# A change to a kernel

A Trainium2 kernel in raw Bass. Each change is traced through the code before it is run; then its result is given, and at the end why.

## The inputs

From the reference program:

~~~python
kernel_name = 'mk_adaln_d2_jaxref_r8_8c3f34'
~~~

The reference program's inputs, by name, type and shape:

~~~text
L0_attn_x: float32 [1, 2048, 128]
L0_attn_Wq: float32 [128, 128]
L0_attn_bq: float32 [128]
L0_attn_Wk: float32 [128, 128]
L0_attn_bk: float32 [128]
L0_attn_Wv: float32 [128, 128]
L0_attn_bv: float32 [128]
L0_ffn_cn_w1: float32 [128, 128]
L0_ffn_cn_b1: float32 [128]
L0_ffn_cn_w2: float32 [128, 64]
L0_ffn_cn_b2: float32 [64]
L0_ffn_cn_w3: float32 [64, 32]
L0_ffn_cn_b3: float32 [32]
L0_ffn_cn_w4: float32 [32, 1]
L0_ffn_cn_b4: float32 [1]
L0_ffn_gc_w1: float32 [128, 64]
L0_ffn_gc_b1: float32 [64]
L0_ffn_gc_w2: float32 [64, 32]
L0_ffn_gc_b2: float32 [32]
L0_ffn_gc_w3: float32 [32, 1]
L0_ffn_gc_b3: float32 [1]
L0_ffn_adaptive_range: float32 [1]
L0_c: float32 [1, 128]
L0_wmod: float32 [128, 768]
L1_attn_W_qkv: float32 [128, 384]
L1_attn_b_qkv: float32 [384]
L1_attn_W_proj: float32 [128, 128]
L1_attn_b_proj: float32 [128]
L1_ffn_w_router: float32 [8, 128]
L1_ffn_w_fc: float32 [8, 64, 128]
L1_ffn_w_proj: float32 [8, 128, 64]
L1_c: float32 [1, 128]
L1_wmod: float32 [128, 768]
~~~

## The kernel

This version passes the check below. Parts that the changes do not touch are left out, as marked.

~~~python
from contextlib import ExitStack
import concourse.bass as bass
from concourse import mybir
P = 128
C = 512
TPC = C // P
ALU = mybir.AluOpType
ACT = mybir.ActivationFunctionType
AX = mybir.AxisListType
F32 = mybir.dt.float32
BF16 = mybir.dt.bfloat16
LN_EPS = 1e-5
# ... lines 13 to 21 left out
def build(nc, x, Wq, bq, Wk, bk, Wv, bv, cn_w1, cn_b1, cn_w2, cn_b2, cn_w3, cn_b3, cn_w4, cn_b4,
          gc_w1, gc_b1, gc_w2, gc_b2, gc_w3, gc_b3, adaptive_range, c0, wmod0,
          W_qkv, b_qkv, W_proj, b_proj, w_router, w_fc, w_proj, c1, wmod1, out):
    _, S, D = x.shape
    T = S // P
    G = S // C
    H2, H3 = cn_w2.shape[1], cn_w3.shape[1]
    assert D == P and H2 == 64 and H3 == 32 and T == 16
    SCALE0 = float(D) ** -0.5
    SCALE1 = float(HEAD_DIM_L1) ** -0.5
    with ExitStack() as ctx:
        def sb(name, shape, dt=F32):
            return ctx.enter_context(nc.sbuf_tensor(name, shape, dt))
        def sem(name):
            return ctx.enter_context(nc.semaphore(name))
# ... lines 37 to 39 left out
        qT = sb("qT", [P, S])
        kT = sb("kT", [P, S])
# ... lines 42 to 48 stand in the diff
        epsilon = sb("epsilon", [P, TPC])
        expert_sel = sb("expert_sel", [EXPERTS, TPC, 2, 64], BF16)
        tie_rank = sb("tie_rank", [P, T, EXPERTS])
# ... lines 52 to 57 stand in the diff
        tanh_c = sb("tanh_c", [P, 2])
# ... lines 59 to 64 stand in the diff
        gate_mag = sb("gate_mag", [P, 3, P])
        gate_row = sb("gate_row", [P, 3, P])
        gcol_sign = sb("gcol_sign", [P, 1])
        gcol_mag = sb("gcol_mag", [P, 1])
        gb0_col = sb("gb0_col", [P, 1])
# ... lines 70 to 116 left out
        mv = sb("mv", [P, 4 * T, 2])
        veps = sb("veps", [P, 4 * T])
# ... lines 119 to 127 stand in the diff
        rinv = sb("rinv", [P, T])
        scores = sb("scores", [P, 2, S])
# ... lines 130 to 132 left out
        mult = sb("mult", [P, S], BF16)
# ... lines 134 to 141 left out
        q1T = qT
        a1 = scores[:, 0, :].rearrange("p (r u t) -> p r u t", r=2, u=2)
        th = scores[:, 1, :].rearrange("p (r u t) -> p r u t", r=2, u=2)
# ... lines 145 to 147 left out
        a2 = sb("a2", [P, 2, C])
        a3 = sb("a3", [2 * H3, 2, C])
        warm = sb("warm", [P, 1])
        lg = sb("lg", [P, T, EXPERTS])
        lgmax = sb("lgmax", [P, T])
        ranked = sb("ranked", [P, T, EXPERTS])
# ... lines 154 to 162 stand in the diff
        b5 = ctx.enter_context(nc.psum_tensor("b5", [P, C], F32))
        b6 = ctx.enter_context(nc.psum_tensor("b6", [P, C], F32))
        b7 = ctx.enter_context(nc.psum_tensor("b7", [P, C], F32))
        bank = [sc4[:, i, :] for i in range(4)] + [b[:, :] for b in (b4, b5, b6, b7)]
# ... lines 167 to 185 stand in the diff
        wmoe_ready = sem("wmoe_ready")
        wvp_psum = sem("wvp_psum")
# ... lines 188 to 195 left out
        side_psum = sem("side_psum")
        side_ready = sem("side_ready")
        lnT_psum = sem("lnT_psum")
        lnT_ready = sem("lnT_ready")
# ... lines 200 to 202 left out
        score_psum = sem("score_psum")
        negmax_ready = sem("negmax_ready")
# ... lines 205 to 207 left out
        attn_psum = sem("attn_psum")
# ... lines 209 to 233 left out
        p1T_ready = sem("p1T_ready")
        attn1_psum = sem("attn1_psum")
# ... lines 236 to 248 left out
        def nchunks(i):
            return (i + TPC) // TPC
        def first_chunk(i):
            return sum(nchunks(j) for j in range(i))
        def width(i, c):
            return min(C, (i + 1) * P - c * C)
        SRING = 4
        REST = ((0, 3), (0, 4), (0, 5), (1, 0), (1, 1), (1, 3), (1, 4))
        KV_RING = (2, 3, 0, 1)
# ... lines 258 to 264 stand in the diff
        ONEHOT_PARTS = ((0, 8), (8, 12), (12, 16))
        def onehot_psum(h):
            a, b = ONEHOT_PARTS[h]
            at = (0, 0, 4 * P)[h]
            return oh_ps[min(h, 1)][0:EXPERTS, at:at + (b - a) * P]
# ... lines 270 to 275 stand in the diff
        out_t = out.rearrange("a (t p) d -> p (a t) d", p=P)
        def col(w):
            return w.rearrange("(p a) -> p a", a=1)
        block = ctx.enter_context(nc.Block())
# ... lines 280 to 292 stand in the diff
            for n in range(3):
                sp.dma_start(bqkv1[:, n:n + 1], col(b_qkv[n * P:(n + 1) * P])).then_inc(ld_l1, 16)
            sp.dma_start(wr_raw[:, :], w_router).then_inc(ld_moe, 16)
            for c in range(TPC):
                sp.dma_start(wfc_raw[:, c, :],
                             w_fc[2 * c:2 * c + 2, :, :].rearrange("u h d -> (u h) d")).then_inc(ld_moe, 16)
            sp.dma_start(wpr_raw[:, :, :], w_proj.rearrange("e d h -> d e h")).then_inc(ld_moe, 16)
            for dst, src in ((w1s[:, :], cn_w1), (w2s[:, :], cn_w2), (g1s[:, :], gc_w1), (g2s[:, :], gc_w2),
                             (g3s[:, :], gc_w3), (w4s[0:H3, :], cn_w4), (w4s[H3:2 * H3, :], cn_w4),
                             (cb1[:, :], col(cn_b1)), (cb2[0:H2, :], col(cn_b2)), (cb2[H2:P, :], col(cn_b2)),
                             (cb3[0:H3, :], col(cn_b3)), (cb3[H3:2 * H3, :], col(cn_b3)),
                             (cb4[:, :], cn_b4.partition_broadcast(P)), (gb1s[:, :], col(gc_b1)),
                             (gb2s[:, :], col(gc_b2)), (gb3s[:, :], gc_b3.partition_broadcast(P)),
                             (arange[:, :], adaptive_range.partition_broadcast(P))):
                sp.dma_start(dst, src).then_inc(ld_ffn0, 16)
            sp.wait_ge(consts_ready, 1)
            for u in range(2):
                sp.dma_start(w3s[u * H2:(u + 1) * H2, u * H3:(u + 1) * H3], cn_w3).then_inc(ld_ffn0, 16)
            for g in range(G):
                sp.wait_ge(out_ready, g + 1)
                sp.dma_start(out_t[:, g * TPC:(g + 1) * TPC, :],
                             xres[:, g * TPC:(g + 1) * TPC, :]).then_inc(stored, 16)
            sp.wait_ge(stored, 16 * G)
        FFN_LOADS = 19
# ... lines 317 to 323 stand in the diff
            pool.memset(epsilon[:, :], LN_EPS)
# ... lines 325 to 351 stand in the diff
                                   pattern=[[-1, 32]], channel_multiplier=1)
            pool.affine_select(out=expert_sel[:, :, :, :], in_=expert_sel[:, :, :, :],
                               compare_op=ALU.not_equal, fill=1.0, base=0,
                               pattern=[[-2, TPC], [-1, 2], [0, 64]],
                               channel_multiplier=1).then_inc(consts_ready, 1)
            pool.wait_ge(bias_row_ready, 1)
            for g in range(G):
                pool.wait_ge(norm_ready, g + 1)
                pool.tensor_tensor(xres[:, g * TPC:(g + 1) * TPC, :], xres[:, g * TPC:(g + 1) * TPC, :],
                                   add0_row[:, :].unsqueeze(1).to_broadcast([P, TPC, P]),
                                   ALU.add).then_inc(res_biased, 1)
# ... lines 363 to 367 left out
            for g in range(G):
                pool.wait_ge(norm_ready, 2 * G + g + 1)
                pool.tensor_tensor(xres[:, g * TPC:(g + 1) * TPC, :], xres[:, g * TPC:(g + 1) * TPC, :],
                                   add1_row[:, :].unsqueeze(1).to_broadcast([P, TPC, P]),
                                   ALU.add).then_inc(res_biased, 1)
# ... lines 373 to 376 left out
                place_query(j, u)
            def last_rstd(g):
# ... lines 379 to 385 stand in the diff
            place_query(0, 0)
            place_query(1, 1)
# ... lines 388 to 398 left out
            last_rstd(G - 1)
        @block.scalar
# ... lines 401 to 410 stand in the diff
            nc.scalar.activation(wqkvT0[:, 0:2, :], bank[0].rearrange("p (n e) -> p n e", n=4)[:, 0:2, :],
                                 ACT.Copy).then_inc(w0T_ready, 1)
            def affine(dst, g, src, layer, shift, scale):
                return nc.scalar.activation(dst[:, g * C:(g + 1) * C], src, ACT.Identity,
                                            bias=modc[:, layer, shift:shift + 1],
                                            scale=modp[:, layer, scale:scale + 1])
            def fetch_side(j):
                act.wait_ge(side_psum, j + 1)
                g, what, src = j // 4, j % 4, side_bank(j)
                if j >= QKV_JOBS:
                    ins = affine(yT, j - QKV_JOBS, src, 0, 3, 4)
                elif what == 0:
                    ins = affine(hT, g, src, 0, 0, 1)
# ... lines 424 to 453 stand in the diff
            def gelu1(r, cyc):
                for u in range(2):
                    act.wait_ge(h1_psum[r], cyc * 2 + (u + 1))
                    nc.scalar.activation(a1[:, r, u, :], bank[2 * r + u], ACT.Gelu, bias=cb1[:, :])\
                  .then_inc(h1_ready[r], 1)
            def gelu2(r, cyc):
                act.wait_ge(h2_psum[r], cyc + 1)
                nc.scalar.activation(a2[:, r, :], bank[4 + r], ACT.Gelu, bias=cb2[:, :]).then_inc(h2_ready[r], 1)
            def gelu3(r, cyc):
                act.wait_ge(h3_psum[r], cyc + 1)
                nc.scalar.activation(a3[:, r, :], bank[4 + r][0:2 * H3, :], ACT.Gelu, bias=cb3[:, :])\
# ... lines 465 to 476 left out
            nc.scalar.activation(g_a1[:, :], bank[5][0:H2, 0:1], ACT.Gelu, bias=gb1s[:, :]).then_inc(gc_ready, 1)
            act.wait_ge(gc_psum, 2)
            nc.scalar.activation(g_a2[:, :], bank[5][0:H3, 0:1], ACT.Gelu, bias=gb2s[:, :]).then_inc(gc_ready, 1)
# ... lines 480 to 497 left out
            def fetch_feature_major(dst, g, src, n):
                nc.scalar.activation(dst[:, g * C:(g + 1) * C], src, ACT.Identity,
                                     bias=bqkv1[:, n:n + 1]).then_inc(kv_ready, 1)
            job = 0
            for g in range(G):
                act.wait_ge(lnT_psum, g + 1)
                affine(hT, g, bank[6 + g % 2], 1, 0, 1).then_inc(lnT_ready, 1)
                for what in range(3 if g == 0 else 2):
                    src = bank[KV_RING[job % 4]]
# ... lines 507 to 510 left out
                    elif what == 1:
                        nc.scalar.activation(v[:, g * TPC:(g + 1) * TPC, :],
                                             src.rearrange("p (t e) -> p t e", t=TPC), ACT.Copy).then_inc(kv_ready, 1)
# ... lines 514 to 518 left out
            def fetch_scores(j, u, c):
                act.wait_ge(s1_psum, j * G + (c + 1))
                nc.scalar.activation(scores[:, u, c * C:(c + 1) * C], bank[c], ACT.Copy).then_inc(s1_ready, 1)
            def sign_scores(j, u):
                act.wait_ge(s1_ready, j * G + G)
                nc.scalar.activation(sign[:, u, 0, :], scores[:, u, :], ACT.Sign, bias=edge_bias[:, 0:1],
                                     scale=SCALE1)
                nc.scalar.activation(sign[:, u, 1, :], scores[:, u, :], ACT.Sign, bias=edge_bias[:, 1:2],
                                     scale=SCALE1).then_inc(signs_ready, 1)
            def attend_act(j, u, scores_too):
                act.wait_ge(bands_done, j + 1)
# ... lines 530 to 541 stand in the diff
                    fetch_scores(j, j, c)
                    if j == 1 and c < G - 1:
# ... lines 544 to 548 left out
            def last_affine(g):
                act.wait_ge(lnT_psum, G + g + 1)
                affine(hT, g, LAST_LN_BANK[g], 1, 3, 4).then_inc(lnT_ready, 1)
# ... lines 552 to 561 left out
            def fetch_onehot(h):
                a, b = ONEHOT_PARTS[h]
                act.wait_ge(ohT_psum, h + 1)
                nc.scalar.activation(ohT[:, a * P:b * P], onehot_psum(h), ACT.Copy).then_inc(ohT_ready, 1)
            for n in range(G * TPC):
                act.wait_ge(fc_psum, n + 1)
                nc.scalar.activation(relu_h[:, n % 2, :], bank[FC_BANK[n % 2]], ACT.Relu).then_inc(relu_ready, 1)
# ... lines 569 to 579 left out
        def _(dve):
            links = [0]
            def link(ins):
                links[0] += 1
                ins.then_inc(dve_chain, 1)
                dve.wait_ge(dve_chain, links[0])
            def nrm_free(n):
                if n < G:
                    dve.wait_ge(side_psum, 4 * n + 1)
                elif n < 2 * G:
                    dve.wait_ge(side_psum, QKV_JOBS + n - G + 1)
                else:
                    dve.wait_ge(lnT_psum, n - 2 * G + 1)
            def ln_stats(n, g):
                for t in range(TPC):
                    last = nc.vector.bn_stats(st[:, n * TPC + t, :], xres[:, g * TPC + t, :])
                link(last)
# ... lines 597 to 599 left out
            def ln_norm(n, g):
                dve.wait_ge(rstd_ready, n + 1)
                if n >= G:
                    nrm_free(n - G)
                for t in range(TPC):
                    k = n * TPC + t
                    last = nc.vector.tensor_scalar(nrm[:, n % G, t, :], xres[:, g * TPC + t, :],
                                                   mv[:, k, 0:1], rstd[:, k:k + 1], ALU.subtract, ALU.mult)
# ... lines 608 to 613 stand in the diff
                                                in1=c_col[:, :], op0=ALU.add, op1=ALU.mult))
            for n in range(2):
# ... lines 616 to 624 stand in the diff
                                                    op0=ALU.add, op1=ALU.mult))
                link(nc.vector.tensor_scalar(mag, mag, GATE_FLOOR, None, ALU.max))
                last = nc.vector.scalar_tensor_tensor(out=out, in0=sgn, scalar=-1.0, in1=mag,
                                                      op0=ALU.add, op1=ALU.mult)
                if done is None:
# ... lines 630 to 659 stand in the diff
                nc.vector.tensor_scalar(g3b[:, :], ones[0:H3, :], g3s[:, :], None, ALU.mult)
                nc.vector.tensor_scalar(cb4h[:, :], cb4[:, :], 0.5, None, ALU.mult)
                nc.vector.tensor_scalar(gb3h[:, :], gb3s[:, :], 0.5, None, ALU.mult)
                nc.vector.tensor_scalar(cpl_b[:, :], arange[:, :], 0.3, None, ALU.mult)
                dve.wait_ge(ld_l1, 96)
                nc.vector.tensor_scalar(bv1_b[:, :], ones[:, :], bqkv1[:, 2:3], None, ALU.mult)\
                  .then_inc(ffn_w_ready, 1)
            def later_weights():
# ... lines 668 to 671 left out
                nc.vector.tensor_tensor(wpr[:, :, :], bank[1].rearrange("p (c e) -> p c e", c=TPC),
                                        gate_row[:, 2, :].unsqueeze(1).to_broadcast([P, TPC, P]), ALU.mult)\
                  .then_inc(wmoe_ready, 1)
            def row_max(i):
# ... lines 676 to 691 stand in the diff
                dve.wait_ge(pT_psum, q + 1)
                nc.vector.tensor_copy(pT[:, q % 2, 0:n, :],
                                      bank[5 + q % 2][:, 0:n * P].rearrange("p (t q) -> p t q", t=n))\
                  .then_inc(pT_ready, 1)
            def context_part(k):
                dve.wait_ge(side_ready, QKV_JOBS + k + 1)
# ... lines 698 to 712 stand in the diff
                    later_weights()
                    for k in range(G - 1):
                        context_part(k)
# ... lines 716 to 723 stand in the diff
                                               in1=xres[:, i, :], op0=ALU.mult, op1=ALU.add).then_inc(attn_added, 1)
                if i % TPC == TPC - 1:
                    dve.wait_ge(attn_added, i + 1)
                    ln_stats(G + i // TPC, i // TPC)
            ln_norm(2 * G - 1, G - 1)
# ... lines 729 to 731 left out
            link(nc.vector.reduce_sum(ctx_sum[:, :], ctx_parts[:, :], AX.X))
            nc.vector.tensor_scalar(ctx_mean[:, :], ctx_sum[:, :], 1.0 / S, None, ALU.mult).then_inc(ctx_ready, 1)
            dve.wait_ge(wvp_psum, 1)
            nc.vector.tensor_tensor(wvp1[:, :], bank[4][:, 0:P], gate_row[:, 1, :], ALU.mult)
# ... lines 736 to 742 left out
            base = links[0]
            dve.wait_ge(tw_ready, G)
            def coupling(r, u, cyc):
                dve.wait_ge(th_ready[r], cyc * 2 + (u + 1))
                nc.vector.tensor_scalar(cpl[:, r, u, :], th[:, r, u, :], cpl_b[:, :], cpl_a[:, :],
                                        ALU.mult, ALU.add).then_inc(dve_chain, 1)
            def couple(r, cyc, at):
                for u in range(2):
# ... lines 751 to 755 left out
                    nc.vector.tensor_tensor(loss[:, r, u, :], cpl[:, r, u, :], ys, ALU.mult).then_inc(dve_chain, 1)
                    dve.wait_ge(dve_chain, at + (2 * u + 2))
                    nc.vector.tensor_tensor(ys, ys, gain[:, r, u, :], ALU.add).then_inc(y_ready[r], 1)
# ... lines 759 to 785 left out
            def bands(j, u, at, i=None, t=None):
# ... lines 787 to 802 left out
                nc.vector.tensor_scalar(band_sum[:, 1, :], band[:, 2, :], BAND_STEPS[2], BAND_BASE,
                                        ALU.mult, ALU.add).then_inc(dve_chain, 1)
# ... lines 805 to 823 left out
            def add_attention(i, u, t):
                dve.wait_ge(attn1_psum, i + 1)
                nc.vector.scalar_tensor_tensor(out=attended[:, t, :], in0=bank[6][:, 0:P], scalar=rinv1[:, u:u + 1],
                                               in1=xres[:, bass.ds(i, 1), :].rearrange("p a d -> p (a d)"),
                                               op0=ALU.mult, op1=ALU.add).then_inc(attn1_added, 1)
# ... lines 829 to 838 left out
            base = links[0]
# ... lines 840 to 891 left out
            for g in range(G):
                for c in range(TPC):
# ... lines 894 to 898 left out
                    nc.vector.tensor_tensor(picked[:, n % 2, :], lrelu2[:, n % 2, :], bank[PICK_BANK[n % 2]], ALU.mult)\
# ... lines 900 to 906 left out
        def _(pe):
            mm = nc.tensor.matmul
            tr = nc.tensor.transpose
            def mod_column(dst, n, j):
# ... lines 911 to 926 stand in the diff
                    last = tr(dst[:, t * P:(t + 1) * P], nrm[:, n % G, t, :], ident[:, :])
                return last
            def side_job(j):
                if j > 4:
                    pe.wait_ge(side_ready, j)
                g, what, dst = j // 4, j % 4, side_bank(j)
                if j >= QKV_JOBS:
                    last = ln_transpose(G + j - QKV_JOBS, dst)
                elif what == 0:
                    last = ln_transpose(g, dst)
                elif what == 3:
                    for t in range(TPC):
                        last = mm(dst[:, t * P:(t + 1) * P], hT[:, g * C + t * P:g * C + (t + 1) * P],
                                  wqkvT0[:, 2, :], start=True, stop=True)
                else:
# ... lines 942 to 953 stand in the diff
                mod_row(bank[7][:, 2 * P:3 * P], 1, 5).then_inc(mod_psum, 1)
            def score_chunks(i):
                for c in range(nchunks(i)):
                    q = first_chunk(i) + c
# ... lines 958 to 965 stand in the diff
                if q >= 2:
# ... lines 967 to 979 stand in the diff
                    k = c * TPC + b
                    last = mm(bank[7][:, 0:P], pT[:, q % 2, b, :], v[:, k, :], start=(k == 0), stop=(k == i))
                if c == nchunks(i) - 1:
                    last.then_inc(attn_psum, 1)
            def later_weights():
                pe.wait_ge(ld_l1, 96)
                pe.wait_ge(ld_moe, 96)
                for c in range(TPC):
                    tr(bank[0][:, c * P:(c + 1) * P], wfc_raw[:, c, :], ident[:, :])
                    tr(bank[1][:, c * P:(c + 1) * P],
                       wpr_raw[:, 2 * c:2 * c + 2, :].rearrange("p u h -> p (u h)"), ident[:, :])
# ... lines 991 to 1005 stand in the diff
                    weigh_values(i, c)
# ... lines 1007 to 1010 left out
            def layer1(r, cyc):
                for u in range(2):
                    k = chunk_of(r, u)
                    pe.wait_ge(y_ready[r], cyc * 2 + (u + 1))
                    mm(bank[2 * r + u], w1s[:, :], yT[:, k * C:(k + 1) * C], start=True, stop=True).then_inc(h1_psum[r], 1)
            def twisted(k):
                mm(bank[TWIST_BANK[k]], twist[:, :], yT[:, k * C:(k + 1) * C], start=True, stop=True)\
# ... lines 1018 to 1024 left out
            pe.wait_ge(side_ready, QKV_JOBS + G)
# ... lines 1026 to 1028 left out
            mm(bank[4][:, P:2 * P], bv1_b[:, :], wproj1[:, :], start=True, stop=True).then_inc(wvp_psum, 1)
            pe.wait_ge(ctx_ready, 1)
            mm(bank[5][0:H2, 0:1], g1s[:, :], ctx_mean[:, :], start=True, stop=True).then_inc(gc_psum, 1)
# ... lines 1032 to 1036 left out
            def layer3(r, cyc):
                pe.wait_ge(h2_ready[r], cyc + 1)
                mm(bank[4 + r][0:2 * H3, :], w3s[:, :], a2[:, r, :], start=True, stop=True).then_inc(h3_psum[r], 1)
# ... lines 1040 to 1045 left out
            mm(bank[5][0:H3, 0:1], g2s[:, :], g_a1[:, :], start=True, stop=True).then_inc(gc_psum, 1)
            pe.wait_ge(gc_ready, 2)
            mm(bank[5][:, 0:1], g3b[:, :], g_a2[:, :], start=True, stop=True).then_inc(gc_psum, 1)
# ... lines 1049 to 1061 left out
            def output(g):
                r, u = 1 - g // 2, g % 2
                pe.wait_ge(gain_ready, g + 1)
                for t in range(TPC):
                    dst = bank[FFN_OUT_BANK[g]][:, t * P:(t + 1) * P]
# ... lines 1067 to 1080 left out
            for g in range(G):
# ... lines 1082 to 1084 left out
                if g >= 2:
                    pe.wait_ge(lnT_ready, g - 1)
# ... lines 1087 to 1089 left out
                pe.wait_ge(lnT_ready, g + 1)
                for what in range(3 if g == 0 else 2):
                    dst = bank[KV_RING[job % 4]]
# ... lines 1093 to 1095 left out
                    if what == 1:
                        for t in range(TPC):
                            last = mm(dst[:, t * P:(t + 1) * P], hT[:, g * C + t * P:g * C + (t + 1) * P],
                                      wvp1[:, :], start=True, stop=True)
                    else:
                        last = features(dst, g, 1 if what == 0 else 0)
                    last.then_inc(kv_psum, 1)
            def score_tile(j, u, first=False):
                pe.wait_ge(q1_ready, j + 1)
                for c in range(G):
                    if not first:
                        pe.wait_ge(s1_ready, (j - 1) * G + (c + 1))
                    mm(bank[c], qbuf[:, u, :], kT[:, c * C:(c + 1) * C], start=True, stop=True).then_inc(s1_psum, 1)
# ... lines 1109 to 1133 stand in the diff
                features(bank[(4, 5, 7)[g - 1]], g, 0).then_inc(kv_psum, 1)
            score_tile(1, 1)
            for u in range(2):
                score_tile(2 + u, u)
                attend(u, u, first=(u == 0))
            with pe.Fori(1, T // 2 - 2) as pair:
                for u in range(2):
                    score_tile(pair * 2 + (2 + u), u)
                    attend(pair * 2 + u, u)
# ... lines 1143 to 1153 stand in the diff
                    k = g * TPC + t
                    last = mm(bank[LOGIT_BANK][:, k * EXPERTS:(k + 1) * EXPERTS], hT[:, k * P:(k + 1) * P], wrT[:, :],
                              start=True, stop=True)
                return last
            def expand(n):
                g, c = n // TPC, n % TPC
                mm(bank[FC_BANK[n % 2]], wfcT[:, c, :], hT[:, g * C:(g + 1) * C], start=True, stop=True).then_inc(fc_psum, 1)
            def pick(n):
                g, c = n // TPC, n % TPC
                mm(bank[PICK_BANK[n % 2]], expert_sel[:, c, :, :].rearrange("p u h -> p (u h)"),
                   ohT[:, g * C:(g + 1) * C], start=True, stop=True).then_inc(mask_psum, 1)
# ... lines 1165 to 1180 left out
            ln_transpose(4 * G - 2, LAST_LN_BANK[2]).then_inc(lnT_psum, 1)
# ... lines 1182 to 1191 left out
            pe.wait_ge(p1T_ready, G * T)
            for n in range(G * TPC):
# ... lines 1194 to 1201 left out
                if n == 2:
                    ln_transpose(4 * G - 1, LAST_LN_BANK[3]).then_inc(lnT_psum, 1)
# ... lines 1204 to 1229 left out
~~~

## The check

Each version is built for the chip and then run in the instruction-level simulator with its race detector on. The run must end, and the outputs must be finite and agree with the reference within bounds. A version can fail by a data race, a semaphore race, a deadlock, NaN or inf, wrong values, a read of memory that it has not written, or a refusal by the build. The simulator fills memory that was never written with NaN and refuses most reads of bytes that still belong to an earlier tile. The race detector takes semaphore waits and drains, with what follows from them, as order. Queue order serves between TensorE's matmuls and transposes, except in the row-tile case below; on another engine it does not order a compute instruction's write after an earlier compute instruction's read, whatever the distance. It also counts as data races, when nothing orders them, two engines on one PSUM bank and 32-partition quadrant, reads included; two matmuls from different row tiles of one tiling mode into one bank and quadrant; and two Pool instructions in which different Q7 cores both read or both write the same 16 partitions, the cores being counted from each operand's start partition. A wait on an engine's compute instruction covers its earlier compute instructions. Most reads of SBUF or PSUM bytes last written under another tensor's name are refused, padding included.

## Change 1, to the kernel above

~~~diff
--- before.py
+++ after.py
@@ -42,7 +42,7 @@
         v = sb("v", [P, T, D])
         ident = sb("ident", [P, P])
         identb = sb("identb", [P, P], BF16)
-        causal = sb("causal", [P, P])
+        causal = sb("causal", [P, P], BF16)
         twist = sb("twist", [P, P])
         ones = sb("ones", [P, P])
         neghalf = sb("neghalf", [P, TPC])
@@ -52,6 +52,7 @@
         wqkv0_raw = sb("wqkv0_raw", [P, 3, P])
         wqkvT0 = sb("wqkvT0", [P, 3, P])
         bqk0 = sb("bqk0", [P, 2])
+        bq0_scaled = sb("bq0_scaled", [P, 1])
         wvT0_raw = sb("wvT0_raw", [P, P])
         bv_row = sb("bv_row", [P, P])
         c_col = sb("c_col", [P, 2])
@@ -59,6 +60,7 @@
         silu_col = sb("silu_col", [P, 2])
         silu_b = sb("silu_b", [P, 2, P])
         wmod = sb("wmod", [P, 2, 6 * P])
+        mod_raw = sb("mod_raw", [P, 3, P])
         modc = sb("modc", [P, 2, 6])
         modp = sb("modp", [P, 2, 6])
         gate_sign = sb("gate_sign", [P, 3, P])
@@ -119,9 +121,8 @@
         rstd = sb("rstd", [P, 4 * T])
         nrm = sb("nrm", [P, G, TPC, P])
         probs = sb("probs", [P, 2, S])
-        pT = sb("pT", [P, 2, TPC, P])
+        pT = sb("pT", [P, 4, TPC, P])
         mx = sb("mx", [P, T, G])
-        mrow = sb("mrow", [P, T])
         negmax = sb("negmax", [P, T])
         rs = sb("rs", [P, T, G])
         rsum = sb("rsum", [P, T])
@@ -154,9 +155,10 @@
         best = sb("best", [P, T])
         onehot = sb("onehot", [P, T, EXPERTS], BF16)
         ohT = sb("ohT", [EXPERTS, S], BF16)
-        relu_h = sb("relu_h", [P, 2, C])
-        lrelu2 = sb("lrelu2", [P, 2, C])
-        picked = sb("picked", [P, 2, C])
+        relu_h = scores[:, 0, 0:2 * C].rearrange("p (r t) -> p r t", r=2)
+        lrelu2 = scores[:, 0, 2 * C:4 * C].rearrange("p (r t) -> p r t", r=2)
+        picked = scores[:, 1, 0:2 * C].rearrange("p (r t) -> p r t", r=2)
+        probs0 = [probs[:, 0, :], probs[:, 1, :], scores[:, 0, :]]
         act2 = probs[:, :, :].rearrange("p b (c t) -> p b c t", c=TPC)
         sc4 = ctx.enter_context(nc.psum_tensor("sc4", [P, 4, C], F32))
         b4 = ctx.enter_context(nc.psum_tensor("b4", [P, C], F32))
@@ -167,19 +169,22 @@
         oh_ps = [bank[0].bitcast(BF16), b6[:, :].bitcast(BF16)]
         ld_x = [sem(f"ld_x{g}") for g in range(G)]
         ld_attn0 = sem("ld_attn0")
+        ld_bias0 = sem("ld_bias0")
         ld_c = sem("ld_c")
-        ld_wmod = [sem(f"ld_wmod{n}") for n in range(2)]
+        ld_wmod = [sem(f"ld_wmod{n}") for n in range(3)]
         ld_ffn0 = sem("ld_ffn0")
         ld_l1 = sem("ld_l1")
         ld_moe = sem("ld_moe")
         pool_chain = sem("pool_chain")
         ident_ready = sem("ident_ready")
+        causal_ready = sem("causal_ready")
         consts_ready = sem("consts_ready")
         tanh_c_ready = sem("tanh_c_ready")
         silu_ready = sem("silu_ready")
         w0T_psum = sem("w0T_psum")
         w0T_ready = sem("w0T_ready")
         mod_psum = sem("mod_psum")
+        mod_fetched = sem("mod_fetched")
         mod_ready = sem("mod_ready")
         w1T_psum = sem("w1T_psum")
         wv1T_ready = sem("wv1T_ready")
@@ -258,7 +263,8 @@
         KV_JOBS = 2 * G + 1
         TWIST_BANK = (6, 0, 1, 7)
         FFN_OUT_BANK = (0, 1, 4, 5)
-        LAST_LN_BANK = [bank[b] for b in (7, 7, 0, 7)]
+        TURN_BANK = (4, 5, 7, 4)
+        LAST_LN_BANK = [bank[b] for b in (5, 7, 0, 7)]
         LOGIT_BANK = 1
         FC_BANK = (2, 3)
         PICK_BANK = (5, 0)
@@ -270,6 +276,11 @@
         QKV_JOBS = 4 * G
         def chunk_of(r, u):
             return 2 * (1 - r) + u
+        def tiles_ahead(i):
+            if i + 2 < 2 * TPC:
+                return [i + 2]
+            return [i + 1] if 2 * TPC <= i + 1 < T else []
+        SIDE_STEPS = QKV_JOBS + G - 1 - 5
         def side_bank(j):
             return bank[4 + j] if j < 4 else bank[4]
         x_t = x.rearrange("a (t p) d -> p (a t) d", p=P)
@@ -280,13 +291,15 @@
         @block.sync
         def _(sp):
             sp.dma_start(xres[:, 0:TPC, :], x_t[:, 0:TPC, :]).then_inc(ld_x[0], 16)
-            sp.dma_start(wmod[:, 0, :], wmod0).then_inc(ld_wmod[0], 16)
+            sp.dma_start(wmod[:, 0, 0:3 * P], wmod0[:, 0:3 * P]).then_inc(ld_wmod[0], 16)
             for n, w in enumerate((Wq, Wk, Wv)):
                 sp.dma_start(wqkv0_raw[:, n, :], w).then_inc(ld_attn0, 16)
-            sp.dma_start(wmod[:, 1, :], wmod1).then_inc(ld_wmod[1], 16)
             for g in range(1, G):
                 sp.dma_start(xres[:, g * TPC:(g + 1) * TPC, :],
                              x_t[:, g * TPC:(g + 1) * TPC, :]).then_inc(ld_x[g], 16)
+                if g == 1:
+                    sp.dma_start(wmod[:, 0, 3 * P:6 * P], wmod0[:, 3 * P:6 * P]).then_inc(ld_wmod[1], 16)
+                    sp.dma_start(wmod[:, 1, :], wmod1).then_inc(ld_wmod[2], 16)
             sp.dma_start(wqkv1[:, :, :], W_qkv.rearrange("d (n e) -> d n e", n=3)).then_inc(ld_l1, 16)
             sp.dma_start(wproj1[:, :], W_proj).then_inc(ld_l1, 16)
             sp.dma_start(bproj_row[:, :], b_proj.partition_broadcast(P)).then_inc(ld_l1, 16)
@@ -317,7 +330,6 @@
         @block.gpsimd
         def _(pool):
             pool.memset(ident[:, :], 0.0)
-            pool.memset(causal[:, :], 0.0)
             pool.memset(ones[:, :], 1.0)
             pool.memset(edge_bias[:, 0:1], -BAND_EDGES[2])
             pool.memset(edge_bias[:, 1:2], -BAND_EDGES[3])
@@ -325,27 +337,29 @@
             pool.memset(neghalf[:, :], -0.5).then_inc(pool_chain, 1)
             pool.wait_ge(pool_chain, 1)
             pool.affine_select(out=ident[:, :], in_=ident[:, :], compare_op=ALU.not_equal, fill=1.0,
+                               base=0, pattern=[[-1, P]], channel_multiplier=1).then_inc(ident_ready, 1)
+            pool.memset(causal[:, :], 0.0)
+            pool.memset(identb[:, :], 0.0).then_inc(pool_chain, 1)
+            pool.wait_ge(pool_chain, 2)
+            pool.affine_select(out=identb[:, :], in_=identb[:, :], compare_op=ALU.not_equal, fill=1.0,
                                base=0, pattern=[[-1, P]], channel_multiplier=1)
             pool.affine_select(out=causal[:, :], in_=causal[:, :], compare_op=ALU.is_ge, fill=MASKED,
-                               base=0, pattern=[[-1, P]], channel_multiplier=1).then_inc(ident_ready, 1)
+                               base=0, pattern=[[-1, P]], channel_multiplier=1).then_inc(causal_ready, 1)
             def ln_rstd(ph, g):
                 n = ph * G + g
                 s = slice(n * TPC, (n + 1) * TPC)
                 pool.wait_ge(stats_ready, n + 1)
                 pool.tensor_scalar(veps[:, s], mv[:, s, 1], LN_EPS, None, ALU.add).then_inc(pool_chain, 1)
-                pool.wait_ge(pool_chain, n + (2 if ph == 0 else 3))
+                pool.wait_ge(pool_chain, n + (3 if ph == 0 else 4))
                 pool.tensor_tensor(rstd[:, s], veps[:, s], neghalf[:, :], ALU.pow).then_inc(rstd_ready, 1)
             for g in range(G):
                 ln_rstd(0, g)
             pool.memset(w3s[:, :], 0.0)
-            pool.memset(identb[:, :], 0.0)
             pool.memset(twist[:, :], 0.0)
             for e in range(EXPERTS):
                 pool.memset(tie_rank[:, :, e:e + 1], float(EXPERTS - e))
             pool.memset(expert_sel[:, :, :, :], 0.0).then_inc(pool_chain, 1)
-            pool.wait_ge(pool_chain, 2 + G)
-            pool.affine_select(out=identb[:, :], in_=identb[:, :], compare_op=ALU.not_equal, fill=1.0,
-                               base=0, pattern=[[-1, P]], channel_multiplier=1)
+            pool.wait_ge(pool_chain, 3 + G)
             for j0, src, sgn in ((0, 64, 1.0), (32, 96, -1.0), (64, 0, -1.0), (96, 32, 1.0)):
                 pool.affine_select(out=twist[:, j0:j0 + 32], in_=twist[:, j0:j0 + 32],
                                    compare_op=ALU.not_equal, fill=sgn, base=-src,
@@ -379,7 +393,7 @@
                 s = slice(3 * T, 3 * T + TPC)
                 pool.wait_ge(stats_ready, g + (3 * G + 1))
                 pool.tensor_tensor(veps[:, s], mv[:, s, 1], epsilon[:, :], ALU.add).then_inc(pool_chain, 1)
-                pool.wait_ge(pool_chain, g + (3 * G + 3))
+                pool.wait_ge(pool_chain, g + (3 * G + 4))
                 pool.tensor_tensor(rstd[:, s], veps[:, s], neghalf[:, :], ALU.pow).then_inc(rstd_ready, 1)
                 pool.tensor_copy(xres[:, bass.ds(g * TPC, TPC), :], attended[:, :, :]).then_inc(res_biased, 1)
             pool.wait_ge(kv_ready, 3)
@@ -401,10 +415,11 @@
         def _(act):
             act.dma_start(c_col[:, 0:1], c0.rearrange("a p -> p a")).then_inc(ld_c, 16)
             act.dma_start(c_col[:, 1:2], c1.rearrange("a p -> p a")).then_inc(ld_c, 16)
-            act.dma_start(bqk0[:, 0:1], col(bq)).then_inc(ld_attn0, 16)
-            act.dma_start(bqk0[:, 1:2], col(bk)).then_inc(ld_attn0, 16)
-            act.dma_start(bv_row[:, :], bv.partition_broadcast(P)).then_inc(ld_attn0, 16)
+            act.dma_start(bqk0[:, 0:1], col(bq)).then_inc(ld_bias0, 16)
+            act.dma_start(bqk0[:, 1:2], col(bk)).then_inc(ld_bias0, 16)
+            act.dma_start(bv_row[:, :], bv.partition_broadcast(P)).then_inc(ld_bias0, 16)
             act.wait_ge(ident_ready, 1)
+            nc.scalar.activation(warm[:, :], ones[:, 0:1], ACT.Tanh)
             act.wait_ge(ld_c, 32)
             nc.scalar.activation(tanh_c[:, :], c_col[:, :], ACT.Tanh, scale=0.5).then_inc(tanh_c_ready, 1)
             act.wait_ge(w0T_psum, 1)
@@ -424,30 +439,38 @@
                 elif what == 3:
                     ins = nc.scalar.activation(v[:, g * TPC:(g + 1) * TPC, :],
                                                src.rearrange("p (t e) -> p t e", t=TPC), ACT.Copy)
+                elif what == 1:
+                    ins = nc.scalar.activation(qT[:, g * C:(g + 1) * C], src, ACT.Identity,
+                                               bias=bq0_scaled[:, :], scale=SCALE0)
                 else:
-                    ins = nc.scalar.activation((qT, kT)[what - 1][:, g * C:(g + 1) * C], src, ACT.Identity,
-                                               bias=bqk0[:, what - 1:what])
+                    ins = nc.scalar.activation(kT[:, g * C:(g + 1) * C], src, ACT.Identity, bias=bqk0[:, 1:2])
                 ins.then_inc(side_ready, 1)
             act.wait_ge(mod_ready, 1)
             for j in range(4):
                 fetch_side(j)
             def exp_tile(i):
                 act.wait_ge(negmax_ready, i + 1)
-                if i >= 2:
-                    act.wait_ge(attn_psum, i - 1)
+                if i >= 3:
+                    act.wait_ge(attn_psum, i - 2)
                 for c in range(nchunks(i)):
                     w = width(i, c)
-                    nc.scalar.activation(probs[:, i % 2, c * C:c * C + w],
+                    nc.scalar.activation(probs0[i % 3][:, c * C:c * C + w],
                                          bank[(first_chunk(i) + c) % SRING][:, 0:w], ACT.Exp,
-                                         bias=negmax[:, i:i + 1], scale=SCALE0,
+                                         bias=negmax[:, i:i + 1],
                                          accum_out=rs[:, i, c:c + 1]).then_inc(exp_done, 1)
             exp_tile(0)
-            for i in range(T):
-                if i == T - 4:
-                    act.wait_ge(mod_ready, 2)
-                if i < T - 1:
-                    fetch_side(4 + i)
-                    exp_tile(i + 1)
+            exp_tile(1)
+            fetch_side(4)
+            act.wait_ge(mod_psum, 2)
+            nc.scalar.activation(mod_raw[:, :, :], bank[7][:, 0:3 * P].rearrange("p (n e) -> p n e", n=3), ACT.Copy)\
+              .then_inc(mod_fetched, 1)
+            for i in range(T - 1):
+                if i == 2:
+                    act.wait_ge(mod_ready, 3)
+                if i < SIDE_STEPS:
+                    fetch_side(5 + i)
+                for j in tiles_ahead(i):
+                    exp_tile(j)
             def fetch_twisted(k):
                 act.wait_ge(tw_psum, k + 1)
                 nc.scalar.activation(vT[:, k * C:(k + 1) * C], bank[TWIST_BANK[k]], ACT.Copy).then_inc(tw_ready, 1)
@@ -530,12 +553,15 @@
                 nc.scalar.activation(probs[:, u, :], probs[:, u, :], ACT.Exp, bias=negmax1[:, u:u + 1],
                                      scale=BAND_UNIT * SCALE1, accum_out=rsum1[:, u:u + 1]).then_inc(exp1_done, 1)
                 for c in range(G):
-                    if scores_too:
-                        fetch_scores(j + 2, u, c)
+                    if scores_too and c in (0, 2):
+                        fetch_scores(j + 2, u, c // 2)
+                    if scores_too and c == G - 1:
+                        fetch_scores(j + 2, u, 2)
                     act.wait_ge(p1T_psum, j * G + (c + 1))
-                    nc.scalar.activation(pT[:, c % 2, :, :], bank[4 + c % 2].rearrange("p (t q) -> p t q", t=TPC),
+                    nc.scalar.activation(pT[:, c, :, :], bank[TURN_BANK[c]].rearrange("p (t q) -> p t q", t=TPC),
                                          ACT.Copy).then_inc(p1T_ready, 1)
                 if scores_too:
+                    fetch_scores(j + 2, u, G - 1)
                     sign_scores(j + 2, u)
             for j in range(2):
                 for c in range(G):
@@ -608,6 +634,7 @@
                 last.then_inc(norm_ready, 1)
             dve.wait_ge(ld_x[0], 16)
             ln_stats(0, 0)
+            ln_norm(0, 0)
             dve.wait_ge(tanh_c_ready, 1)
             dve.wait_ge(ident_ready, 1)
             link(nc.vector.scalar_tensor_tensor(out=silu_col[:, :], in0=tanh_c[:, :], scalar=1.0,
@@ -616,9 +643,6 @@
                 last = nc.vector.tensor_scalar(silu_b[:, n, :], ones[:, :], silu_col[:, n:n + 1], 0.5,
                                                ALU.mult, ALU.mult)
             last.then_inc(silu_ready, 1)
-            dve.wait_ge(w0T_ready, 1)
-            link(nc.vector.tensor_copy(wvT0_raw[:, :], bank[0][:, 2 * P:3 * P]))
-            ln_norm(0, 0)
             def gate(out, sgn, mag, src, done=None):
                 link(nc.vector.tensor_scalar(sgn, src, 0.0, 2.0, ALU.is_ge, ALU.mult))
                 link(nc.vector.scalar_tensor_tensor(out=mag, in0=sgn, scalar=-1.0, in1=src,
@@ -630,30 +654,33 @@
                     link(last)
                 else:
                     last.then_inc(done, 1)
+            dve.wait_ge(ld_bias0, 48)
+            nc.vector.tensor_scalar(bq0_scaled[:, :], bqk0[:, 0:1], SCALE0, None, ALU.mult)
             dve.wait_ge(mod_psum, 1)
             nc.vector.tensor_copy(modc[:, 0, 0:2], bank[1][:, 0:2])
-            nc.vector.tensor_scalar(modp[:, 0, 0:2], bank[1][:, 0:2], 1.0, None, ALU.add)
+            nc.vector.tensor_scalar(modp[:, 0, 0:2], bank[1][:, 0:2], 1.0, None, ALU.add).then_inc(mod_ready, 1)
+            dve.wait_ge(w0T_ready, 1)
+            link(nc.vector.tensor_copy(wvT0_raw[:, :], bank[0][:, 2 * P:3 * P]))
             gate(gate_row[:, 0, :], gate_sign[:, 0, :], gate_mag[:, 0, :], bank[2][:, 0:P])
             nc.vector.tensor_tensor(wqkvT0[:, 2, :], wvT0_raw[:, :], gate_row[:, 0, :], ALU.mult)\
               .then_inc(mod_ready, 1)
             for g in range(1, G):
                 dve.wait_ge(ld_x[g], 16)
                 ln_stats(g, g)
-            dve.wait_ge(ld_attn0, 96)
             nc.vector.tensor_tensor(add0_row[:, :], bv_row[:, :], gate_row[:, 0, :], ALU.mult)\
               .then_inc(bias_row_ready, 1)
             for g in range(1, G):
                 ln_norm(g, g)
             def other_modulation():
-                dve.wait_ge(mod_psum, 2)
+                dve.wait_ge(mod_fetched, 1)
                 for dst, one in ((modc, 0.0), (modp, 1.0)):
-                    nc.vector.tensor_scalar(dst[:, 0, 3:6], bank[7][:, 0:3], one, None, ALU.add)
-                    nc.vector.tensor_scalar(dst[:, 1, 0:2], bank[7][:, 3:5], one, None, ALU.add)
-                    nc.vector.tensor_scalar(dst[:, 1, 3:5], bank[7][:, 5:7], one, None, ALU.add)
-                gate(gb0_col[:, :], gcol_sign[:, :], gcol_mag[:, :], bank[7][:, 2:3])
+                    nc.vector.tensor_scalar(dst[:, 0, 3:6], mod_raw[:, 0, 0:3], one, None, ALU.add)
+                    nc.vector.tensor_scalar(dst[:, 1, 0:2], mod_raw[:, 0, 3:5], one, None, ALU.add)
+                    nc.vector.tensor_scalar(dst[:, 1, 3:5], mod_raw[:, 0, 5:7], one, None, ALU.add)
+                gate(gb0_col[:, :], gcol_sign[:, :], gcol_mag[:, :], mod_raw[:, 0, 2:3])
                 nc.vector.tensor_scalar(gb0_diag[:, :], ident[:, :], gb0_col[:, :], None, ALU.mult)
                 gate(gate_row[:, 1:3, :], gate_sign[:, 1:3, :], gate_mag[:, 1:3, :],
-                     bank[7][:, P:3 * P].rearrange("p (n e) -> p n e", n=2), mod_ready)
+                     mod_raw[:, 1:3, :], mod_ready)
             def net_weights():
                 dve.wait_ge(ld_ffn0, 16 * FFN_LOADS)
                 nc.vector.tensor_scalar(w4b[:, :], ones[0:2 * H3, :], w4s[:, :], None, ALU.mult)
@@ -676,16 +703,13 @@
                 n = nchunks(i)
                 for c in range(n):
                     q = first_chunk(i) + c
-                    w = width(i, c)
                     dve.wait_ge(score_psum, q + 1)
-                    s = bank[q % SRING]
-                    if c == n - 1:
-                        link(nc.vector.tensor_tensor(s[:, w - P:w], s[:, w - P:w], causal[:, :], ALU.add))
-                    last = nc.vector.reduce_max(mx[:, i, c:c + 1], s[:, 0:w], AX.X)
-                link(last)
-                link(nc.vector.reduce_max(mrow[:, i:i + 1], mx[:, i, 0:n], AX.X))
-                nc.vector.tensor_scalar(negmax[:, i:i + 1], mrow[:, i:i + 1], -SCALE0, None, ALU.mult)\
-                  .then_inc(negmax_ready, 1)
+                    last = nc.vector.tensor_reduce((negmax[:, i:i + 1] if n == 1 else mx[:, i, c:c + 1]),
+                                                   bank[q % SRING][:, 0:width(i, c)], AX.X, ALU.max, negate=(n == 1))
+                if n > 1:
+                    link(last)
+                    last = nc.vector.tensor_reduce(negmax[:, i:i + 1], mx[:, i, 0:n], AX.X, ALU.max, negate=True)
+                last.then_inc(negmax_ready, 1)
             def fetch_pT(i, c):
                 q = first_chunk(i) + c
                 n = width(i, c) // P
@@ -698,15 +722,17 @@
                 nc.vector.reduce_sum(ctx_parts[:, k:k + 1], yT[:, k * C:(k + 1) * C], AX.X)\
                   .then_inc(y_ready[1 - k // 2], 1)
             row_max(0)
-            other_modulation()
+            row_max(1)
             for i in range(T):
                 n = nchunks(i)
                 for c in range(min(2, n)):
                     fetch_pT(i, c)
-                if i + 1 < T:
-                    row_max(i + 1)
+                for j in tiles_ahead(i):
+                    row_max(j)
                 for c in range(2, n):
                     fetch_pT(i, c)
+                if i == 0:
+                    other_modulation()
                 if i == 3:
                     net_weights()
                 if i == T - 1:
@@ -716,8 +742,9 @@
                 if i >= TPC and i % TPC == 0:
                     ln_norm(G + i // TPC - 1, i // TPC - 1)
                 dve.wait_ge(exp_done, first_chunk(i + 1))
-                link(nc.vector.reduce_sum(rsum[:, i:i + 1], rs[:, i, 0:n], AX.X))
-                link(nc.vector.reciprocal(rinv[:, i:i + 1], rsum[:, i:i + 1]))
+                if n > 1:
+                    link(nc.vector.reduce_sum(rsum[:, i:i + 1], rs[:, i, 0:n], AX.X))
+                link(nc.vector.reciprocal(rinv[:, i:i + 1], rsum[:, i:i + 1] if n > 1 else rs[:, i, 0:1]))
                 dve.wait_ge(attn_psum, i + 1)
                 dve.wait_ge(res_biased, i // TPC + 1)
                 nc.vector.scalar_tensor_tensor(out=xres[:, i, :], in0=bank[7][:, 0:P], scalar=rinv[:, i:i + 1],
@@ -911,16 +938,16 @@
                 return mm(dst, wmod[:, n, j * P:(j + 1) * P], silu_b[:, n, 0:1], start=True, stop=True)
             def mod_row(dst, n, j):
                 return mm(dst, silu_b[:, n, :], wmod[:, n, j * P:(j + 1) * P], start=True, stop=True)
-            pe.wait_ge(ident_ready, 1)
-            pe.wait_ge(ld_attn0, 96)
-            for n in range(3):
-                last = tr(bank[0][:, n * P:(n + 1) * P], wqkv0_raw[:, n, :], ident[:, :])
-            last.then_inc(w0T_psum, 1)
             pe.wait_ge(silu_ready, 1)
             pe.wait_ge(ld_wmod[0], 16)
             mod_column(bank[1][:, 0:1], 0, 0)
             mod_column(bank[1][:, 1:2], 0, 1)
             mod_row(bank[2][:, 0:P], 0, 2).then_inc(mod_psum, 1)
+            pe.wait_ge(ident_ready, 1)
+            pe.wait_ge(ld_attn0, 48)
+            for n in range(3):
+                last = tr(bank[0][:, n * P:(n + 1) * P], wqkv0_raw[:, n, :], ident[:, :])
+            last.then_inc(w0T_psum, 1)
             def ln_transpose(n, dst):
                 pe.wait_ge(norm_ready, n + 1)
                 for t in range(TPC):
@@ -942,12 +969,15 @@
                     last = mm(dst, wqkvT0[:, what - 1, :], hT[:, g * C:(g + 1) * C], start=True, stop=True)
                 last.then_inc(side_psum, 1)
             side_job(0)
-            pe.wait_ge(mod_ready, 1)
+            pe.wait_ge(w0T_ready, 1)
             pe.wait_ge(side_ready, 1)
-            for j in range(1, 4):
-                side_job(j)
+            side_job(1)
+            side_job(2)
+            pe.wait_ge(mod_ready, 2)
+            side_job(3)
             def mod_rest():
                 pe.wait_ge(ld_wmod[1], 16)
+                pe.wait_ge(ld_wmod[2], 16)
                 for k, (n, j) in enumerate(REST):
                     mod_column(bank[7][:, k:k + 1], n, j)
                 mod_row(bank[7][:, P:2 * P], 1, 2)
@@ -958,8 +988,12 @@
                     w = width(i, c)
                     if q >= SRING:
                         pe.wait_ge(exp_done, q - SRING + 1)
-                    mm(bank[q % SRING][:, 0:w], qT[:, i * P:(i + 1) * P], kT[:, c * C:c * C + w],
-                       start=True, stop=True).then_inc(score_psum, 1)
+                    diagonal = c == nchunks(i) - 1
+                    last = mm(bank[q % SRING][:, 0:w], qT[:, i * P:(i + 1) * P], kT[:, c * C:c * C + w],
+                              start=True, stop=not diagonal)
+                    if diagonal:
+                        last = mm(bank[q % SRING][:, w - P:w], identb[:, :], causal[:, :], start=False, stop=True)
+                    last.then_inc(score_psum, 1)
             def transpose_probs(i, c):
                 q = first_chunk(i) + c
                 pe.wait_ge(exp_done, q + 1)
@@ -967,13 +1001,13 @@
                     pe.wait_ge(pT_ready, q - 1)
                 for b in range(width(i, c) // P):
                     last = tr(bank[5 + q % 2][:, b * P:(b + 1) * P],
-                              probs[:, i % 2, c * C + b * P:c * C + (b + 1) * P], ident[:, :])
+                              probs0[i % 3][:, c * C + b * P:c * C + (b + 1) * P], ident[:, :])
                 last.then_inc(pT_psum, 1)
             def weigh_values(i, c):
                 q = first_chunk(i) + c
                 pe.wait_ge(pT_ready, q + 1)
                 if c == 0 and i == 0:
-                    pe.wait_ge(mod_ready, 2)
+                    pe.wait_ge(mod_fetched, 1)
                 if c == 0 and i >= 1:
                     pe.wait_ge(attn_added, i)
                 for b in range(width(i, c) // P):
@@ -991,15 +1025,19 @@
                 tr(bank[2][:, 0:P], wqkv1[:, 2, :], ident[:, :])
                 tr(bank[2][:, P:P + EXPERTS], wr_raw[:, :], ident[0:EXPERTS, 0:EXPERTS]).then_inc(w1T_psum, 1)
             pe.wait_ge(side_ready, 4)
+            pe.wait_ge(causal_ready, 1)
             score_chunks(0)
+            score_chunks(1)
+            side_job(4)
             mod_rest()
             for i in range(T):
                 n = nchunks(i)
                 for c in range(min(2, n)):
                     transpose_probs(i, c)
-                if i < T - 1:
-                    side_job(4 + i)
-                    score_chunks(i + 1)
+                if i < SIDE_STEPS:
+                    side_job(5 + i)
+                for j in tiles_ahead(i):
+                    score_chunks(j)
                 for c in range(n):
                     if i == T - 1 and c == n - 1:
                         later_weights()
@@ -1109,25 +1147,26 @@
             def attend(j, u, first=False):
                 pe.wait_ge(exp1_done, j + 1)
                 def turn(c):
-                    if not (first and c < 2):
-                        pe.wait_ge(p1T_ready, j * G + (c - 1))
+                    if c == 0 and not first:
+                        pe.wait_ge(p1T_ready, j * G)
+                    if c == G - 1:
+                        pe.wait_ge(p1T_ready, j * G + 1)
                     for b in range(TPC):
-                        last = tr(bank[4 + c % 2][:, b * P:(b + 1) * P],
+                        last = tr(bank[TURN_BANK[c]][:, b * P:(b + 1) * P],
                                   probs[:, u, c * C + b * P:c * C + (b + 1) * P], ident[:, :])
                     last.then_inc(p1T_psum, 1)
-                turn(0)
-                turn(1)
+                for c in range(G - 1):
+                    turn(c)
                 for c in range(G):
                     pe.wait_ge(p1T_ready, j * G + (c + 1))
                     if c == 0 and not first:
                         pe.wait_ge(attn1_added, j)
                     for b in range(TPC):
                         k = c * TPC + b
-                        last = mm(bank[6][:, 0:P], pT[:, c % 2, b, :], v[:, k, :], start=(k == 0), stop=(k == T - 1))
-                    if c == G - 1:
-                        last.then_inc(attn1_psum, 1)
-                    elif c + 2 < G:
-                        turn(c + 2)
+                        last = mm(bank[6][:, 0:P], pT[:, c, b, :], v[:, k, :], start=(k == 0), stop=(k == T - 1))
+                    if c == 0:
+                        turn(G - 1)
+                last.then_inc(attn1_psum, 1)
             pe.wait_ge(kv_ready, KV_JOBS)
             score_tile(0, 0, first=True)
             for g in range(1, G):
@@ -1143,11 +1182,9 @@
             for j in range(T - 4, T - 1):
                 if j + 2 < T:
                     score_tile(j + 2, j % 2)
-                if j == T - 2:
-                    pe.wait_ge(lnT_ready, G + 1)
+                attend(j, j % 2)
                 if j > T - 4:
                     ln_transpose(3 * G + j - (T - 3), LAST_LN_BANK[j - (T - 3)]).then_inc(lnT_psum, 1)
-                attend(j, j % 2)
             def logits(g):
                 pe.wait_ge(lnT_ready, G + g + 1)
                 for t in range(TPC):
~~~

### Trace

1. Hunks in order.
- Constants: `causal` becomes BF16; `bq0_scaled` and `mod_raw` are new; `pT` gets 4 slots; `mrow` goes.
- `relu_h`, `lrelu2`, `picked` become views of `scores`; `probs0` has three slots, the third being `scores[:, 0, :]`.
- Semaphores `ld_bias0`, a third `ld_wmod`, `causal_ready`, `mod_fetched`.
- `TURN_BANK`, `LAST_LN_BANK[0]` = bank 5, `tiles_ahead`, `SIDE_STEPS`; DMA split.
- Pool: `identb` and `causal` built early, `pool_chain` shifted by one.
- ACT: bias loads, `warm`, scaled q, exp two tiles ahead, `mod_raw` copy, new score/turn interleave.
- DVE: early `ln_norm(0, 0)`, modulation reordered, `tensor_reduce` with negate, single-chunk sums skipped.
- PE: modulation first, mask by matmul, `side_job(4)` early, three turns ahead, `ln_transpose` after `attend`.

2. Space. `pT` adds 4096 bytes, `mod_raw` 1536, `bq0_scaled` a small pad. The three removed tensors free 12288. The total falls.

3. Pool counts. `neghalf` gives 1, `identb` memset 2, `ln_rstd(0, g)` 3+g with wait n+3, `expert_sel` 7 = 3+G. Phase 1, n=4: value 8, wait n+4 = 8. After n=11 the value is 15; `last_rstd(0)` makes 16 and waits 3G+4 = 16. The counts agree. The causal memset precedes the identb memset, and wait 2 covers it.

4. Loads. `ld_attn0` has three DMAs and wait 48; `ld_bias0` three and 48; each `ld_wmod` one and 16. Every wait is the full total, as the Trainium skill's page "DMA: Bandwidth & Descriptors" requires. `bq0_scaled` is written on DVE after `ld_bias0`, before the increment of `mod_ready` to 1, which ACT awaits ahead of `fetch_side(0)`. `kT`'s `bqk0` and `add0_row`'s `bv_row` follow from that same wait.

5. Start-up cycle? ACT makes `tanh_c` after `ident_ready`; DVE does `ln_norm(0, 0)`, needing only Pool's first rstd, then silu. PE writes banks 1 and 2, then bank 0. ACT reads bank 0, raises `w0T_ready`; DVE then copies bank 0. PE's `mod_ready` wait of 2 covers DVE's reads of banks 0, 1 and 2 before `score_chunks(0)` writes bank 0. `side_job(1)` has `w0T_ready` and `side_ready` 1. No cycle forms. `warm` reads `ones`, set before `ident_ready`.

6. Bank 7 for modulation. Job 3 is fetched by `side_ready` 4 before `mod_rest`. ACT copies columns 0 to 3P after `mod_psum` 2; columns 7 to 127 hold job 3's data, so nothing unwritten is read. `weigh_values(0, 0)` waits `mod_fetched`. `mod_ready` goes to 3 in `other_modulation` at DVE step 0; ACT waits 3 at i=2, before any affine that uses `modc[:, 0, 3:4]` and `modp[:, 0, 4:5]` (job 16, i=11).

7. Mask. Is the accumulation sound? The first matmul starts over w columns, then `identb` times `causal` adds with start=False on the last 128. The "PSUM" page says a matmul without `first_mm` adds where the bit is set; the first matmul set it. `identb` as lhsT gives `causal` unchanged. `causal_ready` follows the identb select on Pool and is awaited. On the chip the unstopped left columns are harmless, since `last_mm` has no effect. `score_psum` still rises once per chunk. q and its bias carry SCALE0, so exp with scale 1 and the negated maximum agree with the old form.

8. Look-ahead tiles: i=0..5 give tile i+2 (2..7), i=6 nothing, i=7..14 give 8..15. Every tile occurs once. Data: tile 4 is scored at step 2 after `side_job(7)`, which waits `side_ready` 7, covering jobs 5 and 6. Tile 8 at step 7 follows job 12's wait, past 9 and 10. Tile 12 at step 11 follows job 16's wait, past 13 and 14. Values of group 1 (job 7) precede step 4's wait of 9. Jobs end at 5+13 = 18, as before. Job 18 at PE step 13 needs `norm_ready` 7, raised at DVE step 12 after pT fetches and `row_max(13)`, whose scores PE issues at step 12.

9. Ring and probs slots. Tile 5 (q 6, 7) waits `exp_done` 3 and 4 at step 3; exp of tile 3 needs `attn_psum` 1. Tile 8 (q 12..14) waits 9..11, tiles 6 and 7; exp of 7 needs `attn_psum` 5, from step 4. Tile 13 (q 28..31) waits 25..28, tile 12, exp at ACT step 11. None points forward. `exp_tile(i)` waits `attn_psum` i-2, meaning tile i-3, the same slot's last user, is read by PE. A PE write of a score bank follows exp, which follows DVE's maximum.

10. `scores` as slot 2 and later as MoE buffers. Tile 14's transposes end before PE's FFN matmuls, whose `h1_psum` gates `a1`. ACT's MoE loop stands after `attend_act(15)`, so the last exp is issued, and `bands_done` before it is waited for, when `relu_h` is written. ACT's own Sign reads are ordered through `signs_ready`, which DVE's band work presumably awaits; those lines are left out. The tensor's name is unchanged.

11. Layer 1 turns. Banks 4, 5, 7 hold q features; `score_tile(2, 0)` at c=3 needs `s1_ready` 8, the ACT fetch of tile 1 chunk 3. The feature fetches stand under `if j == 1 and c < G - 1`, ahead of it, though their lines are left out. In `attend(j)` the first turn waits `p1T_ready` 4j, so all copies of tile j-1 are done; the fourth reuses bank 4 after 4j+1. ACT writes `pT[:, c]` after `p1T_psum` 4j+c+1, behind PE's reads of tile j-1. Chunks 0, 1, 2 are fetched at c=0, 2, 3 and chunk 3 after the loop: each once, in order. `score_tile(j+2)` is issued whole before `attend(j)`, so ACT's waits can be met.

12. Final LN banks. At j=13 `ln_transpose` writes bank 5 after `attend(13)` waited for its copy. `attend(14)`'s turn(1) overwrites bank 5: has ACT's `last_affine(0)` read it? PE waits `exp1_done` 15, raised in `attend_act(14)`. The old PE waited `lnT_ready` G+1 before `attend(14)`, so in the passing code `last_affine(0)` must precede `attend_act(14)`, else it would hang; ACT's call lines are left out and unchanged. Hence the wait covers the read. If it stood even before `attend_act(13)`, the new PE order would hang; that line is unseen. Likewise bank 7 and `last_affine(1)` before `attend_act(15)`. Group 3's bank 7 write follows `p1T_ready` 64.

13. Remaining DVE edits. With n=1 the negated maximum goes straight to `negmax`, and the reciprocal reads `rs[:, i, 0:1]` after `exp_done`. With n>1, links order both steps. `mod_raw` operands are SBUF, start at partition 0.

14. Weighing: no printed line shows a fault. The riskiest new access is turn(1) of `attend(14)` on bank 5, closed by `pe.wait_ge(exp1_done, j + 1)` given ACT's order; the residual risk is that unseen order, as a hang or bank race. The forecast is a pass.

Verdict before the run: it passes the check (chance of passing: 77 in 100).

### Result

The version passed the check.

## Why change 1 passed

A near version failed with a data race:

~~~text
RaceCondition: Single-core race (core 0)
READ(bq0_scaled) without proper synchronization with prior op WRITE(bq0_scaled) which is DVE instruction #18, but this READ is only synchronized with DVE instructions through #17.
Prior Instruction I-855 : DVE TensorScalarPtr wait:S[ld_bias0]>=48 out=[dt.float32@bq0_scaled_set:[[1, 128], [1, 1]]] in=[dt.float32@bqk0_set:[[2, 128], [1, 1]], 0.08838834764831845] op0=AluOpType.mult reverse0=False op1=AluOpType.bypass reverse1=False apply_transpose=False is_tensor_scalar_addr=False is_scalar_tensor_tensor=False is_tensor_tensor_scan=False negate_second_output=False 
[cut]
~~~

From that version to this one:

~~~diff
--- before.py
+++ after.py
@@ -655,9 +655,9 @@
                 else:
                     last.then_inc(done, 1)
+            dve.wait_ge(ld_bias0, 48)
+            nc.vector.tensor_scalar(bq0_scaled[:, :], bqk0[:, 0:1], SCALE0, None, ALU.mult)
             dve.wait_ge(mod_psum, 1)
             nc.vector.tensor_copy(modc[:, 0, 0:2], bank[1][:, 0:2])
             nc.vector.tensor_scalar(modp[:, 0, 0:2], bank[1][:, 0:2], 1.0, None, ALU.add).then_inc(mod_ready, 1)
-            dve.wait_ge(ld_bias0, 48)
-            nc.vector.tensor_scalar(bq0_scaled[:, :], bqk0[:, 0:1], SCALE0, None, ALU.mult)
             dve.wait_ge(w0T_ready, 1)
             link(nc.vector.tensor_copy(wvT0_raw[:, :], bank[0][:, 2 * P:3 * P]))
~~~

The easiest break is the new `bq0_scaled`, written on DVE and read by ACT as the bias of the `what == 1` branch in `fetch_side`. ACT's only printed wait on DVE before those fetches is `act.wait_ge(mod_ready, 1)`, and the first increment of `mod_ready` sits on the `modp[:, 0, 0:2]` instruction. The deciding rule, from the check's text, is that a wait on an engine's compute instruction covers its earlier compute instructions, not later ones.

In this version `nc.vector.tensor_scalar(bq0_scaled[:, :], bqk0[:, 0:1], SCALE0, None, ALU.mult)` stands before that increment, so the wait covers the write.

In the near version the same two lines stood just after the increment. The message says so: the write is "DVE instruction #18", while the READ "is only synchronized with DVE instructions through #17". I-855 is the `bq0_scaled` write, with `wait:S[ld_bias0]>=48`; #17 is therefore likely the `modp` instruction. The reader is not named in the printed part; it is likely ACT's first q fetch. On a chip, a late bias load could leave ACT reading an unset bias in the near version (not run).

The trace in hindsight. Step 4 decided it: it places the `bq0_scaled` write before the increment of `mod_ready` to 1, the exact order that the near version lacked. Its counts hold: three loads give 48 on `ld_attn0` and on `ld_bias0`.

Steps 10, 11 and 12 rested in part on left-out lines: the DVE band waits, the q feature fetches and the place of the `last_affine` calls. The pass settles for the simulator the doubt in step 12 that "the new PE order would hang", and the bank 5 race with it. Step 14 ranked turn(1) of `attend(14)` as riskiest; the run shown beside this one broke at the access of step 4 instead.

To carry over. When a change adds a derived operand that another engine reads, check that its write is issued no later than the instruction carrying the increment that the reader awaits; a write just after it is not covered.
